# Decoder with linear, cross and top-64 attention, quantised feed-forward and experts

A Trainium2 kernel in raw Bass, and a series of changes to it. Each change is traced through the code, then its result is given.

The kernel runs 16 sequences in two halves, each half as two slots of four sequences, and every engine walks the same `Fori` loops over halves and layers. In each attention core eight blocks pass through a pipeline: Pool spreads keys into `kblk`, the tensor engine writes scores into banks 0 to 3, the scores are copied into one of three `S` slots, Pool subtracts the row maximum into one of two `E` slots, and the scalar engine takes exponentials. In the top-k core the vector engine also finds a threshold `theta` per row and head, with help from the scalar engine's `far` activations, and raises `prob_done` when the weights in `E` are final. The tensor engine then transposes `E` through banks 4 and 5, the scalar engine copies the result to `PT`, and matmuls form the outputs in banks 6 and 7. Counting semaphores such as `s_mm`, `s_out`, `sub_done`, `pt_mm`, `pt_done` and `o_mm` order the hand-overs between engines and the reuse of slots.

## The inputs

The reference program's inputs, by name, type and shape:

~~~text
x: float32 [16, 128, 128]
ctx_1024: float32 [16, 128, 128]
mask_1x1xSxS2_ik0: int32 [1, 1, 128, 128]
L0_attn_Wq: float32 [4, 128, 128]
L0_attn_bq: float32 [4, 128]
L0_attn_Wk: float32 [4, 128, 128]
L0_attn_bk: float32 [4, 128]
L0_attn_Wv: float32 [4, 128, 128]
L0_attn_bv: float32 [4, 128]
L0_attn_Wo: float32 [4, 128, 128]
L0_attn_bo: float32 [4, 128]
L0_attn_W1: float32 [4, 128, 512]
L0_attn_b1: float32 [4, 512]
L0_attn_W2: float32 [4, 512, 128]
L0_attn_b2: float32 [4, 128]
L0_attn_ln1_s: float32 [4, 128]
L0_attn_ln1_b: float32 [4, 128]
L0_attn_ln2_s: float32 [4, 128]
L0_attn_ln2_b: float32 [4, 128]
L0_attn_lnf_s: float32 [128]
L0_attn_lnf_b: float32 [128]
L0_xattn_Wq: float32 [128, 128]
L0_xattn_bq: float32 [128]
L0_xattn_Wk: float32 [128, 128]
L0_xattn_bk: float32 [128]
L0_xattn_Wv: float32 [128, 128]
L0_xattn_bv: float32 [128]
L0_xattn_Wo: float32 [128, 128]
L0_xattn_bo: float32 [128]
L0_ffn_w1: float32 [512, 128]
L0_ffn_conv_w: float32 [512, 1, 3]
L0_ffn_conv_b: float32 [512]
L0_ffn_w2: float32 [128, 512]
L1_attn_w_qkv_w: float32 [384, 128]
L1_attn_w_qkv_b: float32 [384]
L1_attn_w_out_w: float32 [128, 128]
L1_attn_w_out_b: float32 [128]
L1_xattn_wqg: float32 [128]
L1_xattn_bqg: float32 [128]
L1_xattn_wkg: float32 [128]
L1_xattn_bkg: float32 [128]
L1_xattn_wvg: float32 [128]
L1_xattn_bvg: float32 [128]
L1_xattn_wql: float32 [128]
L1_xattn_bql: float32 [128]
L1_xattn_wkl: float32 [128]
L1_xattn_bkl: float32 [128]
L1_xattn_wvl: float32 [128]
L1_xattn_bvl: float32 [128]
L1_xattn_wp: float32 [128]
L1_xattn_bp: float32 [128]
L1_ffn_Wg: float32 [8, 128, 512]
L1_ffn_Wu: float32 [8, 128, 512]
L1_ffn_Wd: float32 [8, 512, 128]
~~~

## The kernel

This version passes the check below. Parts that the changes do not touch are left out, as marked.

~~~python
from contextlib import ExitStack
import numpy as np
import concourse.bass as bass
from concourse import mybir
F32 = mybir.dt.float32
BF16 = mybir.dt.bfloat16
I32 = mybir.dt.int32
ALU = mybir.AluOpType
ACT = mybir.ActivationFunctionType
AX = mybir.AxisListType
P = 128
NSEQ = 16
SLOTS = 2
G = 4
HALVES = NSEQ // (SLOTS * G)
W = G * P
L = 4
H, DH = 16, 8
FH = 512
CH = FH // P
EH, ED = 4, 32
NEXP = 8
TOPK = 64
ROUNDS = TOPK // 8
EPS = 1e-5
EPS_ATTN = 1e-6
RSQRT_DH = float(1.0 / np.sqrt(np.float32(DH)))
MAGIC = 12582912.0
NEG = -1e9 * float(np.sqrt(DH))
TAKEN = -3.0e38
FAR = float(2 ** 100)
NEAR = 16
TSTEPS = 9
VA = DH + 2
LN_IN, LN_A, LN_F, LN_B, LN_C, LN_D, LN_E, LN_M = 0, 1, 2 * L + 1, 2 * L + 2, 2 * L + 3, 2 * L + 4, 2 * L + 5, 2 * L + 6
NLN = 2 * L + 7
TR_A, TR_B, TR_D, TR_M = 0, 2 * L, 2 * L + 1, 2 * L + 2
NTR = 2 * L + 3
NB = SLOTS * G
def decoder(nc, x, ctx, mask, aw, acolA, acolB, arow, w2a, bw, bcol, brow, cw, cconv, dw, dcol, drow,
            erow, ecol, mg, mu, md, ident_d, const_d, pos_d, out):
    stack = ExitStack()
    with stack:
        def sb(name, shape, dt=F32):
            return stack.enter_context(nc.sbuf_tensor(name, shape, dt))
        def sem(name):
            return stack.enter_context(nc.semaphore(name))
        def sems(name):
            return [sem(f"{name}{s}") for s in range(SLOTS)]
        def sbs(name, shape, dt=F32):
            return [sb(f"{name}{s}", shape, dt) for s in range(SLOTS)]
        psum = stack.enter_context(nc.psum_tensor("psum", [P, 8, 512], F32))
        def bank(k, n=1):
            return psum[:, k:k + n, :].rearrange("p a c -> p (a c)")
        def bank4(k):
            return psum[:, k, :].rearrange("p (b c) -> p b c", b=G)
# ... lines 57 to 126 left out
        S = [sb(f"S{i}", [P, H, P]) for i in range(3)]
# ... lines 128 to 141 left out
        E = [sb(f"E{i}", [P, H, P]) for i in range(2)]
        PT = [t[:, :, :].rearrange("p c t -> p (c t)").rearrange("p (h k) -> p h k", h=H) for t in big]
# ... lines 144 to 184 left out
        def nth(s, n):
            return n * SLOTS + (s - (SLOTS - 1))
        def met(eng):
            eng.sem_inc({nc.gpsimd: met_pool, nc.vector: met_dve, nc.sync: met_sp}[eng], 1)
        block = stack.enter_context(nc.Block())
        SL = range(SLOTS)
# ... lines 191 to 198 left out
            def load_x(s, first):
                sp.dma_start(xin[s][:, :, :], xv[:, bass.ds(first, G), :]).then_inc(x_in[s], 16)
            def load_ctx(s, first):
                sp.dma_start(ctxt[s][:, :, :], cv[:, bass.ds(first, G), :]).then_inc(ctx_in[s], 16)
            def layer(t, l):
                return t[bass.ds(l, 1)].rearrange("o p c -> (o p) c")
            def row(l, a, b):
                return arow[bass.ds(l, 1), a * P:b * P].to_broadcast([P, (b - a) * P])
            def load_qkv(l):
                sp.dma_start(wqkv[:, :], layer(aw, l)[:, 0:3 * P]).then_inc(wqkv_in, 16)
                sp.dma_start(colA[:, :], layer(acolA, l)).then_inc(wqkv_in, 16)
                sp.dma_start(rowkv[:, :], row(l, 0, 2)).then_inc(wqkv_in, 16)
            def load_out(l):
                sp.dma_start(wo[:, :], layer(aw, l)[:, 3 * P:4 * P]).then_inc(wo_in, 16)
                sp.dma_start(rowo[:, :], row(l, 2, 3)).then_inc(wo_in, 16)
            def load_up(l):
                sp.dma_start(w1[:, :], layer(aw, l)[:, 4 * P:8 * P]).then_inc(w1_in, 16)
                sp.dma_start(colB[:, :], layer(acolB, l)).then_inc(w1_in, 16)
            def load_down(l):
                sp.dma_start(w2[:, :, :].rearrange("p a c -> p (a c)"), layer(w2a, l)).then_inc(w2_in, 16)
                sp.dma_start(row2[:, :], row(l, 3, 4)).then_inc(w2_in, 16)
            def load_expert(k, e):
                sp.dma_start(wg[k][:, :], layer(mg, e)).then_inc(wexp_in[k], 16)
                sp.dma_start(wu[k][:, :], layer(mu, e)).then_inc(wexp_in[k], 16)
                sp.dma_start(wd[k][:, :, :].rearrange("p a c -> p (a c)"), layer(md, e)).then_inc(wexp_in[k], 16)
# ... lines 224 to 263 left out
        def _(pool):
# ... lines 265 to 270 left out
            pool.dma_start(rowe[:, :, :].rearrange("p a c -> p (a c)"), erow.to_broadcast([P, 10 * P])).then_inc(ew_in, 16)
            pool.dma_start(cole[:, :], ecol).then_inc(ew_in, 16)
            pool.memset(neg_half[:, :], -0.5)
            pool.memset(ones[:, :], 1.0)
            for s in SL:
                pool.memset(vv[s][:, :, P:P + 2], 1.0)
                pool.memset(vaug[s][:, :, :, DH:VA], 1.0)
                pool.memset(cbuf[s][:, :, 0:1], 0.0)
                pool.memset(cbuf[s][:, :, P + 1:P + 2], 0.0)
            pool.memset(zeros[:, :], 0.0).then_inc(preset, 1)
            pool.wait_ge(preset, 1)
            pool.wait_ge(consts_in, 64)
            def ln_rsqrt(s, n):
                pool.wait_ge(ln_var, nth(s, n + 1))
                met(pool)
                pool.tensor_scalar(veps[s][:, :], mv[s][:, :, 1], EPS, None, ALU.add).then_inc(ln_veps, 1)
                pool.wait_ge(ln_veps, nth(s, n + 1))
                pool.tensor_tensor(rstd[s][:, :], veps[s][:, :], neg_half[:, :], ALU.pow).then_inc(ln_rstd, 1)
            def bc(row):
                return row.unsqueeze(1).to_broadcast([P, G, P])
            def core(off, hf, att):
                for b in range(NB + 1):
                    if b < NB:
                        s, c = b // G, b % G
                        if c == 0:
                            pool.wait_ge(pk_done, nth(s, hf * 2 + att + 1))
                        if b >= 2:
                            pool.wait_ge(s_mm, hf * (2 * NB) + (off + b - 1))
                        pool.tensor_tensor(kblk[b % 2][:, :, :],
                                           kT[s][:, c * P:(c + 1) * P].unsqueeze(1).to_broadcast([P, 4, P]),
                                           head_in_quad.unsqueeze(2).to_broadcast([P, 4, P]), ALU.mult).then_inc(kblk_done, 1)
                    if b >= 1:
                        a = b - 1
                        pool.wait_ge(m_done, hf * (2 * NB) + (off + a + 1))
                        if a >= 2:
                            pool.wait_ge(pt_mm, hf * (8 * NB) + 4 * (off + a - 1))
                        pool.tensor_tensor(E[a % 2][:, :, :], S[a % 3][:, :, :],
                                           smax[a % 2][:, :].unsqueeze(2).to_broadcast([P, H, P]), ALU.subtract).then_inc(sub_done, 1)
            with pool.Fori(0, HALVES) as hf:
                n0 = hf * NLN
                for s in SL:
                    ln_rsqrt(s, n0 + LN_IN)
                with pool.Fori(0, L) as l:
                    i = hf * L + l
                    for s in SL:
                        ln_rsqrt(s, n0 + l * 2 + LN_A)
                    for s in SL:
                        pool.wait_ge(k_raw, nth(s, i + 1))
                        met(pool)
                        pool.tensor_scalar(kp[s][:, :, :], kk[s][:, :, :], 0.0, None, ALU.max).then_inc(k_relu, 1)
                    pool.wait_ge(wo_in, i * 32 + 32)
                    for s in SL:
                        pool.tensor_tensor(xb[s][:, :, :], xs[s][:, :, :], bc(rowo[:, :]), ALU.add).then_inc(xbo_done, 1)
                    for s in SL:
                        ln_rsqrt(s, n0 + l * 2 + (LN_A + 1))
                    pool.wait_ge(w2_in, i * 32 + 32)
                    for s in SL:
                        pool.tensor_tensor(xb[s][:, :, :], xs[s][:, :, :], bc(row2[:, :]), ALU.add).then_inc(xb2_done, 1)
                for s in SL:
# ... lines 330 to 362 left out
                for s in SL:
                    pool.wait_ge(e_step[s], hf * 5 + 5)
                    pool.tensor_tensor(ablk[s][:, :, :].rearrange("p a (q e) -> p a q e", q=EH),
                                       seT[s][:, :, :].unsqueeze(2).to_broadcast([P, 2 * G, EH, ED]),
                                       quad_of.unsqueeze(1).unsqueeze(3).to_broadcast([P, 2 * G, EH, ED]), ALU.mult).then_inc(e_blk, 1)
                for s in SL:
                    ln_rsqrt(s, n0 + LN_M)
        @block.scalar
        def _(act):
            def hT_copy(s, m, k, scale=None, bias=None):
                act.wait_ge(hT_mm, nth(s, m + 1))
                if scale is None:
                    act.copy(hT[s][:, :], bank(k)).then_inc(hT_done, 1)
                else:
                    act.activation(hT[s][:, :], bank(k), ACT.Identity, bias=bias, scale=scale).then_inc(hT_done, 1)
            def copy_probs(off, hf, a):
                for g in range(4):
                    act.wait_ge(pt_mm, hf * (8 * NB) + 4 * (off + a) + g + 1)
                    if g == 0 and a >= 2:
                        act.wait_ge(o_mm, hf * (2 * NB) + (off + a - 1))
                    act.copy(PT[a % 2][:, 4 * g:4 * g + 4, :].rearrange("p h k -> p (h k)"), bank(4 + g % 2)).then_inc(pt_done, 1)
            def exponentials(off, hf, a):
                act.wait_ge(sub_done, hf * (2 * NB) + (off + a + 1))
                act.activation(E[a % 2][:, :, :], E[a % 2][:, :, :], ACT.Exp, scale=RSQRT_DH).then_inc(exp_done, 1)
            def core_cross(hf):
                for b in range(NB + 2):
                    if 1 <= b <= NB:
                        exponentials(0, hf, b - 1)
                    if b >= 2:
                        copy_probs(0, hf, b - 2)
            def core_topk(hf):
                for b in range(NB + 2):
                    if b < NB:
                        act.wait_ge(s_mm, hf * (2 * NB) + (NB + b + 1))
                        if b >= 3:
                            act.wait_ge(prob_done, hf * NB + (b - 2))
                        act.copy(S[b % 3][:, :, :].rearrange("p h k -> p (h k)"), bank(0, 4)).then_inc(s_out, 1)
                    if 1 <= b <= NB:
                        exponentials(NB, hf, b - 1)
                    if b < NB:
                        act.wait_ge(t_side, hf * (4 * NB) + 4 * (b + 1))
                        for hd in range(H):
                            ins = act.activation(far[b % 2][:, hd, :], far[b % 2][:, hd, :], ACT.Identity,
                                                 bias=fadd[b % 2][:, hd:hd + 1], scale=fmul[b % 2][:, hd:hd + 1])
                        ins.then_inc(far_done, 1)
                    if b >= 2:
                        copy_probs(NB, hf, b - 2)
            act.wait_ge(preset, 1)
            with act.Fori(0, HALVES) as hf:
                with act.Fori(0, L) as l:
                    i = hf * L + l
                    m = hf * NTR + l * 2
                    act.wait_ge(wqkv_in, i * 48 + 48)
                    for s in SL:
                        hT_copy(s, m, 4 * s, colA[:, 0:1], colA[:, 1:2])
                    for s in SL:
                        act.wait_ge(q_mm, nth(s, i + 1))
                        act.activation(qe[s][:, :], bank(4 * s + 1), ACT.Exp, bias=colA[:, 2:3]).then_inc(q_exp, 1)
                        act.wait_ge(k_raw, nth(s, i + 1))
                        act.activation(ke[s][:, :, :], kk[s][:, :, :], ACT.Exp).then_inc(k_exp, 1)
                    for s in SL:
                        act.wait_ge(atT_mm, nth(s, i + 1))
                        act.copy(atT[s][:, :], bank(4 * s)).then_inc(atT_done, 1)
                    act.wait_ge(w1_in, i * 32 + 32)
                    for s in SL:
                        hT_copy(s, m + 1, 4 * s + 1, colB[:, 0:1], colB[:, 1:2])
                    for c in range(CH):
                        for s in SL:
# ... lines 431 to 433 left out
                for s in SL:
                    act.wait_ge(ctxT_mm, nth(s, hf + 1))
                    act.copy(ctxT[s][:, :], bank(4 * s + 1)).then_inc(ctxT_done, 1)
                for s in SL:
                    hT_copy(s, hf * NTR + TR_B, 4 * s)
                for s in SL:
                    act.wait_ge(pk_mm, nth(s, hf * 2 + 1))
                    act.activation(kT[s][:, :], bank(4 * s + 2), ACT.Identity, bias=catt[0][:, 1:2]).then_inc(pk_done, 1)
                    act.wait_ge(pq_mm, nth(s, hf * 2 + 1))
                    act.activation(qT[s][:, :], bank(4 * s + 1), ACT.Identity, bias=catt[0][:, 0:1]).then_inc(pq_done, 1)
                core_cross(hf)
                for s in SL:
                    act.wait_ge(oT_mm, nth(s, hf * 2 + 1))
                    act.copy(atT[s][:, :], bank(s)).then_inc(oT_done, 1)
                act.wait_ge(cw_in, 32)
                act.wait_ge(wq_done, 1)
                for s in SL:
                    act.wait_ge(c_q1T_mm, nth(s, hf + 1))
                    act.copy(hqT[s][:, :], bank(4 * s).bitcast(BF16)[:, 0:W]).then_inc(c_q1T, 1)
                    act.wait_ge(c_rs_mm, nth(s, hf + 1))
                    act.activation(rsb[s][:, :], bank(4 * s + 1), ACT.Copy, scale=wscale[:, 0:1]).then_inc(c_rs, 1)
# ... lines 455 to 463 left out
                for c in range(CH):
                    for s in SL:
                        act.wait_ge(c_q2T_mm, nth(s, hf * CH + c + 1))
                        act.copy(q2T[s][:, c, :], bank(4 * s + c % 2).bitcast(BF16)[:, 0:W]).then_inc(c_q2T, 1)
                for s in SL:
                    hT_copy(s, hf * NTR + TR_D, 4 * s)
                for s in SL:
                    act.wait_ge(pk_mm, nth(s, hf * 2 + 2))
                    act.activation(kT[s][:, :], bank(4 * s + 2), ACT.Identity, bias=catt[1][:, 1:2]).then_inc(pk_done, 1)
                    act.wait_ge(pq_mm, nth(s, hf * 2 + 2))
                    act.activation(qT[s][:, :], bank(4 * s + 1), ACT.Identity, bias=catt[1][:, 0:1]).then_inc(pq_done, 1)
                for s in SL:
                    act.wait_ge(tmean_mm, nth(s, hf + 1))
                    act.mul(tmean[s][:, :, :].rearrange("p b h -> p (b h)"), bank(4 * s + 1)[:, 0:G * H], 1.0 / P).then_inc(tmean_done, 1)
                core_topk(hf)
                for s in SL:
                    act.wait_ge(oT_mm, nth(s, hf * 2 + 2))
                    act.copy(atT[s][:, :], bank(s)).then_inc(oT_done, 1)
                act.wait_ge(ew_in, 32)
                for s in SL:
                    act.activation(qT[s][:, :], ctxT[s][:, :], ACT.Identity, bias=cole[:, 1:2], scale=cole[:, 0:1]).then_inc(e_v[s], 1)
                    act.activation(kT[s][:, :], ctxT[s][:, :], ACT.Identity, bias=cole[:, 3:4], scale=cole[:, 2:3]).then_inc(e_v[s], 1)
                for s in SL:
                    act.wait_ge(e_sub, nth(s, hf + 1))
# ... lines 488 to 498 left out
                for s in SL:
                    act.wait_ge(y_mm, nth(s, hf + 1))
                    act.copy(sg[s][:, :], bank(s)).then_inc(y_copy, 1)
        @block.tensor
        def _(pe):
            def transposes(dst, src, eye, last_sem):
                for b in range(G):
                    mm = pe.transpose(dst[:, b * P:(b + 1) * P], src[:, b, :], eye)
                mm.then_inc(last_sem, 1)
            def hT_tr(s, n, k):
                pe.wait_ge(ln_h, nth(s, n + 1))
                transposes(bank(k), h[s], ident[:, :], hT_mm)
            def project(att, hf):
                w = watt[att]
                for s in SL:
                    pe.wait_ge(hT_done, nth(s, hf * NTR + ((TR_B, TR_D)[att] + 1)))
                    kvT = ctxT[s] if att == 0 else hT[s]
                    pe.matmul(bank(4 * s + 2), w[:, P:2 * P], kvT[:, :], start=True, stop=True).then_inc(pk_mm, 1)
                    pe.matmul(bank(4 * s + 1), w[:, 0:P], hT[s][:, :], start=True, stop=True).then_inc(pq_mm, 1)
                    for b in range(G):
                        mm = pe.matmul(bank4(4 * s + 3)[:, b, :], kvT[:, b * P:(b + 1) * P], w[:, 2 * P:3 * P], start=True, stop=True)
                    mm.then_inc(pv_mm, 1)
            def mean_scores(hf):
                for s in SL:
                    pe.wait_ge(pq_done, nth(s, hf * 2 + 2))
                    pe.wait_ge(kmean_done, nth(s, hf + 1))
                    for b in range(G):
                        mm = pe.matmul(bank(4 * s + 1)[:, b * H:(b + 1) * H], qT[s][:, b * P:(b + 1) * P], kmean[s][:, b, :], start=True, stop=True)
                    mm.then_inc(tmean_mm, 1)
            def core(off, hf, att):
                probs = exp_done if att == 0 else prob_done
                nprobs = hf * NB if att == 1 else hf * (2 * NB)
                pe.wait_ge(pv_done, nth(SLOTS - 1, hf * 2 + att + 1))
                pe.wait_ge(pq_done, nth(SLOTS - 1, hf * 2 + att + 1))
                if att == 1:
                    pe.wait_ge(tmean_done, nth(SLOTS - 1, hf + 1))
                for b in range(NB + 2):
                    if b < NB:
                        s, c = b // G, b % G
                        n = hf * (2 * NB) + (off + b)
                        pe.wait_ge(kblk_done, n + 1)
                        if b >= 1:
                            pe.wait_ge(s_out, n)
                        for q in range(4):
                            mm = pe.matmul(bank(q), qT[s][32 * q:32 * q + 32, c * P:(c + 1) * P],
                                           kblk[b % 2][32 * q:32 * q + 32, :, :].rearrange("p h k -> p (h k)"), start=True, stop=True)
                        mm.then_inc(s_mm, 1)
                    if att == 1 and 1 <= b <= NB:
                        pe.wait_ge(ok_done, hf * NB + b)
                        pe.matmul(bank(6 + (b - 1) % 2)[:, 200:204], ones[:, :], okq[(b - 1) % 2][:, :], start=True, stop=True).then_inc(bad_mm, 1)
                    if b >= 2:
                        a = b - 2
                        s, c = a // G, a % G
                        n = hf * (2 * NB) + (off + a)
                        pe.wait_ge(probs, nprobs + ((off if att == 0 else 0) + a + 1))
                        for g in range(4):
                            if a >= 1 or g >= 2:
                                pe.wait_ge(pt_done, n * 4 + (g - 1))
                            for j in range(4):
                                mm = pe.transpose(bank(4 + g % 2)[:, j * P:(j + 1) * P], E[a % 2][:, 4 * g + j, :], ident[:, :])
                            mm.then_inc(pt_mm, 1)
                        pe.wait_ge(pt_done, n * 4 + 4)
                        if a >= 2:
                            pe.wait_ge(o_done, n - 1)
                        for hd in range(H):
                            mm = pe.matmul(bank(6 + a % 2)[:, hd * VA:(hd + 1) * VA], PT[a % 2][:, hd, :], vaug[s][:, c, hd, :], start=True, stop=True)
                        mm.then_inc(o_mm, 1)
                for s in SL:
                    pe.wait_ge(o_done, hf * (2 * NB) + (off + G * (s + 1)))
                    transposes(bank(s), at[s], ident[:, :], oT_mm)
                for s in SL:
                    pe.wait_ge(oT_done, nth(s, hf * 2 + att + 1))
                    for b in range(G):
                        mm = pe.matmul(bank4(2 + s)[:, b, :], atT[s][:, b * P:(b + 1) * P], watt[att][:, 3 * P:4 * P], start=True, stop=True)
                    mm.then_inc(ao_mm, 1)
            pe.wait_ge(consts_in, 64)
            pe.wait_ge(preset, 1)
            pe.wait_ge(wq_sem, 2)
            pe.matmul(bank(7)[:, 0:2], ones[:, :], wsum[:, :], start=True, stop=True).then_inc(wsum_mm, 1)
            with pe.Fori(0, HALVES) as hf:
                n0 = hf * NLN
                with pe.Fori(0, L) as l:
                    i = hf * L + l
                    m = hf * NTR + l * 2
                    for s in SL:
                        hT_tr(s, n0 + l * 2 + LN_A, 4 * s)
                    pe.wait_ge(wqkv_in, i * 48 + 48)
                    for s in SL:
# ... lines 587 to 589 left out
                        mm.then_inc(kv_mm, 1)
                        pe.matmul(bank(4 * s + 1), wqkv[:, 0:P], hT[s][:, :], start=True, stop=True).then_inc(q_mm, 1)
                    for s in SL:
                        pe.wait_ge(k_pos, nth(s, i + 1))
# ... lines 594 to 617 left out
                    for c in range(CH):
                        for s in SL:
                            pe.matmul(bank(4 * s + (2, 3, 0, 1)[c]), w1[:, c * P:(c + 1) * P], hT[s][:, :], start=True, stop=True).then_inc(w1_mm, 1)
                    pe.wait_ge(w2_in, i * 32 + 32)
                    for s in SL:
# ... lines 623 to 638 left out
                for s in SL:
                    pe.wait_ge(c_q1, nth(s, hf + 1))
                    transposes(bank(4 * s).bitcast(BF16), hqb[s], identb[:, :], c_q1T_mm)
                    pe.wait_ge(c_diag, nth(s, hf + 1))
                    pe.matmul(bank(4 * s + 1), ones[:, :], yT[s][:, :, :].rearrange("p b t -> p (b t)"), start=True, stop=True).then_inc(c_rs_mm, 1)
                for c in range(CH):
                    for s in SL:
                        if c == 0:
                            pe.wait_ge(c_q1T, nth(s, hf + 1))
                        else:
                            pe.wait_ge(c_deq, nth(s, hf * CH + c))
                        pe.matmul(bank(4 * s + 2), wcq[:, 0, c * P:(c + 1) * P], hqT[s][:, :], start=True, stop=True).then_inc(c_f1_mm, 1)
                    for s in SL:
                        pe.wait_ge(c_conv, nth(s, hf * CH + c + 1))
# ... lines 653 to 696 left out
                with pe.Fori(0, NEXP // 2) as p:
                    e = hf * (NEXP // 2) + p
                    n = e * 16
                    for u in range(16 + 2):
                        if u < 16:
# ... lines 702 to 706 left out
                            pe.matmul(bank(2 + s), wg[k][:, c * P:(c + 1) * P], hT[s][:, :], start=True, stop=True)
                            pe.matmul(bank(4 + s), wu[k][:, c * P:(c + 1) * P], hT[s][:, :], start=True, stop=True).then_inc(gu_mm, 1)
                        if u >= 2:
                            v = u - 2
# ... lines 711 to 723 left out
        def _(dve):
            def layer_norm(s, n, src=None):
                src = xs[s] if src is None else src
                for b in range(G):
                    ins = dve.bn_stats(stats[s][:, b, :], src[:, b, :])
                ins.then_inc(ln_stats, 1)
                dve.wait_ge(ln_stats, nth(s, n + 1))
                met(dve)
                for b in range(G):
                    ins = dve.bn_aggr(mv[s][:, b, :], stats[s][:, b, :])
                ins.then_inc(ln_var, 1)
            def normalize(s, n, src=None):
                src = xs[s] if src is None else src
                dve.wait_ge(ln_rstd, nth(s, n + 1))
                for b in range(G):
                    ins = dve.tensor_scalar(h[s][:, b, :], src[:, b, :], mv[s][:, b, 0:1], rstd[s][:, b:b + 1], ALU.subtract, ALU.mult)
                ins.then_inc(ln_h, 1)
            def ln(n):
                for s in SL:
                    dve.wait_ge(x_upd, nth(s, n))
                    layer_norm(s, n)
                for s in SL:
                    normalize(s, n)
            def values(att, hf):
                for s in SL:
                    dve.wait_ge(pv_mm, nth(s, hf * 2 + att + 1))
                    for b in range(G):
                        ins = dve.tensor_tensor(vaug[s][:, b, :, 0:DH], bank4(4 * s + 3)[:, b, :].rearrange("p (h d) -> p h d", h=H),
                                                ratt[att][:, 0:P].rearrange("p (h d) -> p h d", h=H), ALU.add)
                    ins.then_inc(pv_done, 1)
            def head_outputs(off, hf, a):
                n = hf * (2 * NB) + (off + a)
                dve.wait_ge(o_mm, n + 1)
                o = bank(6 + a % 2)[:, 0:H * VA].rearrange("p (h d) -> p h d", h=H)
                dve.reciprocal(zden[a % 2][:, :], o[:, :, DH]).then_inc(z_done, 1)
                dve.wait_ge(z_done, n + 1)
                dve.tensor_tensor(at[a // G][:, a % G, :].rearrange("p (h d) -> p h d", h=H), o[:, :, 0:DH],
                                  zden[a % 2][:, :].unsqueeze(2).to_broadcast([P, H, DH]), ALU.mult).then_inc(o_done, 1)
            def above_mean(hf, b):
                t, s, c = b % 2, b // G, b % G
                k = hf * (4 * NB) + 4 * b
                if c == 0:
                    dve.wait_ge(tmean_done, nth(s, hf + 1))
                dve.wait_ge(s_out, hf * (2 * NB) + (NB + b + 1))
                for hd in range(H):
                    ins = dve.tensor_scalar(far[t][:, hd, :], S[b % 3][:, hd, :], tmean[s][:, c, hd:hd + 1], 0.0, ALU.is_ge, ALU.add,
                                            accum_out=cnt[t][:, hd:hd + 1])
                ins.then_inc(t_side, 1)
                dve.wait_ge(t_side, k + 1)
                dve.tensor_scalar(above[t][:, :], cnt[t][:, :], float(TOPK), None, ALU.is_ge)
                dve.tensor_scalar(okd[t][:, :], cnt[t][:, :], -1.0, TOPK - 0.5, ALU.mult, ALU.add)
                dve.tensor_scalar(dist[t][:, :], cnt[t][:, :], TOPK - 0.5, None, ALU.subtract).then_inc(t_side, 1)
                dve.wait_ge(t_side, k + 2)
                dve.tensor_tensor(dist[t][:, :], dist[t][:, :], okd[t][:, :], ALU.max)
                dve.tensor_scalar(ngr[t][:, :], above[t][:, :], -2.0, 1.0, ALU.mult, ALU.add)
                dve.tensor_scalar(fmul[t][:, :], above[t][:, :], -2.0 * FAR, FAR, ALU.mult, ALU.add)
                dve.tensor_scalar(fadd[t][:, :], above[t][:, :], FAR, None, ALU.mult).then_inc(t_side, 1)
                dve.wait_ge(t_side, k + 3)
                dve.tensor_scalar(okd[t][:, :], dist[t][:, :], NEAR - 1.0, None, ALU.is_le)
                dve.tensor_tensor(hit[t][:, :, :], half_count.unsqueeze(1).to_broadcast([P, H, NEAR]),
                                  dist[t][:, :].unsqueeze(2).to_broadcast([P, H, NEAR]), ALU.is_equal).then_inc(t_side, 1)
            def short_way(hf, b):
                t = b % 2
                k = (hf * NB + b) * TSTEPS
                dve.wait_ge(far_done, hf * NB + (b + 1))
                for hd in range(H):
                    ins = dve.scalar_tensor_tensor(Wk[:, hd, :], S[b % 3][:, hd, :], ngr[t][:, hd:hd + 1], far[t][:, hd, :], ALU.mult, ALU.subtract)
                ins.then_inc(t_step, 1)
                dve.wait_ge(t_step, k + 1)
                met(dve)
                for hd in range(H):
                    ins = dve.max(near[:, hd, 0:8], Wk[:, hd, :])
                ins.then_inc(t_step, 1)
                dve.wait_ge(t_step, k + 2)
                met(dve)
                for hd in range(H):
                    ins = dve.match_replace(Wk[:, hd, :], near[:, hd, 0:8], Wk[:, hd, :], TAKEN)
                ins.then_inc(t_step, 1)
                dve.wait_ge(t_step, k + 3)
# ... lines 803 to 811 left out
                dve.tensor_tensor(theta[t][:, :], picked[:, :], ngr[t][:, :], ALU.mult)
                dve.tensor_tensor(same[:, :, :], near[:, :, :], picked[:, :].unsqueeze(2).to_broadcast([P, H, NEAR]), ALU.is_equal).then_inc(t_step, 1)
                dve.wait_ge(t_step, k + 7)
                dve.tensor_reduce(okh[t][:, :], same[:, :, :], AX.X, ALU.add).then_inc(t_step, 1)
                dve.wait_ge(t_step, k + 8)
                dve.scalar_tensor_tensor(okh[t][:, :], okh[t][:, :], 1.0, okd[t][:, :], ALU.is_equal, ALU.mult).then_inc(t_step, 1)
                dve.wait_ge(t_step, k + 9)
                dve.tensor_reduce(okq[t][:, :], okh[t][:, :].rearrange("p (q j) -> p q j", j=4), AX.X, ALU.add).then_inc(ok_done, 1)
            def long_way(b, q):
                heads = range(4 * q, 4 * q + 4)
# ... lines 822 to 832 left out
            def keep_from_theta(b, heads):
                for hd in heads:
                    dve.scalar_tensor_tensor(E[b % 2][:, hd, :], S[b % 3][:, hd, :], theta[b % 2][:, hd:hd + 1], E[b % 2][:, hd, :], ALU.is_ge, ALU.mult)
            def weights(hf, b):
                t = b % 2
                n = hf * NB + b
                dve.wait_ge(bad_mm, n + 1)
                dve.tensor_scalar(bad[t][0:1, 0:4], bank(6 + t)[0:1, 200:204], -1.0, float(4 * P), ALU.mult, ALU.add)
                dve.tensor_reduce(settled_f[t][0:1, 0:1], bank(6 + t)[0:1, 200:204], AX.X, ALU.add).then_inc(bad_done, 1)
# ... lines 842 to 857 left out
                dve.sem_inc(prob_done, 1)
            def residual(att, hf, n):
                for s in SL:
                    dve.wait_ge(ao_mm, nth(s, hf * 2 + att + 1))
                    dve.wait_ge(xba_done[s], hf * 3 + (1, 3)[att])
                    dve.tensor_tensor(xs[s][:, :, :], bank4(2 + s), xb[s][:, :, :], ALU.add).then_inc(x_upd, 1)
            def act_scales(s, n):
                dve.wait_ge(c_step[s], n + 1)
                dve.tensor_scalar(amax[s][:, :], amax[s][:, :], 1e-5, None, ALU.max).then_inc(c_step[s], 1)
                dve.wait_ge(c_step[s], n + 2)
                dve.reciprocal(asc[s][:, :], amax[s][:, :]).then_inc(c_step[s], 1)
                dve.wait_ge(c_step[s], n + 3)
                dve.tensor_scalar(asc[s][:, :], asc[s][:, :], 127.0, None, ALU.mult).then_inc(c_step[s], 1)
# ... lines 871 to 874 left out
            for k in range(2):
                dve.tensor_reduce(wsum[:, k:k + 1], wc_raw[:, k, :], AX.X, ALU.add, apply_absolute_value=True).then_inc(wq_sem, 1)
            dve.wait_ge(wsum_mm, 1)
            dve.tensor_scalar(wscale[:, :], bank(7)[:, 0:2], 1.0 / (P * FH), 1e-5, ALU.mult, ALU.max).then_inc(wq_sem, 1)
# ... lines 879 to 883 left out
            dve.wait_ge(wq_sem, 6)
            dve.tensor_scalar(wc_raw[:, :, :], wc_raw[:, :, :], MAGIC, 1.0, ALU.subtract, ALU.min).then_inc(wq_sem, 1)
            dve.wait_ge(wq_sem, 7)
            dve.tensor_scalar(wcq[:, :, :], wc_raw[:, :, :], -1.0, None, ALU.max).then_inc(wq_done, 1)
# ... lines 888 to 890 left out
            with dve.Fori(0, HALVES) as hf:
# ... lines 892 to 900 left out
                with dve.Fori(0, L) as l:
# ... lines 902 to 904 left out
                    for s in SL:
                        dve.wait_ge(kv_mm, nth(s, i + 1))
                        kv = bank(4 * s + 2, 2).rearrange("p (b c) -> p b c", b=G)
                        dve.tensor_tensor(kk[s][:, :, :], kv[:, :, 0:P], rowkv[:, 0:P].unsqueeze(1).to_broadcast([P, G, P]), ALU.add).then_inc(k_raw, 1)
                        dve.tensor_tensor(vv[s][:, :, 0:P], kv[:, :, P:2 * P], rowkv[:, P:2 * P].unsqueeze(1).to_broadcast([P, G, P]), ALU.add).then_inc(v_raw, 1)
                        dve.wait_ge(q_exp, nth(s, i + 1))
                        dve.tensor_scalar(qT[s][:, :], bank(4 * s + 1), colA[:, 2:3], 0.0, ALU.add, ALU.max).then_inc(q_relu, 1)
                    for s in SL:
                        dve.wait_ge(k_exp, nth(s, i + 1))
                        dve.wait_ge(k_relu, nth(s, i + 1))
                        dve.scalar_tensor_tensor(kp[s][:, :, :], ke[s][:, :, :], 1.0, kp[s][:, :, :], ALU.min, ALU.add).then_inc(k_pos, 1)
                        dve.wait_ge(q_relu, nth(s, i + 1))
                        dve.scalar_tensor_tensor(qT[s][:, :], qe[s][:, :], 1.0, qT[s][:, :], ALU.min, ALU.add).then_inc(q_pos, 1)
                    for s in SL:
                        dve.wait_ge(kvs_mm, nth(s, i + 1))
                        kv = bank(4 * s, 2).rearrange("p (b c) -> p b c", b=G)
                        dve.tensor_tensor(kvs[s][:, :, 0:P], kv[:, :, 0:P], same_head.unsqueeze(1).to_broadcast([P, G, P]), ALU.mult)
                        dve.tensor_tensor(kvs[s][:, :, P:P + H], kv[:, :, P:P + 1].to_broadcast([P, G, H]),
                                          head_of.unsqueeze(1).to_broadcast([P, G, H]), ALU.mult).then_inc(kv_sum, 1)
                    for s in SL:
                        dve.wait_ge(lin_mm, nth(s, i + 1))
# ... lines 926 to 930 left out
                        dve.tensor_tensor(at[s][:, :, :].rearrange("p b (h d) -> p b h d", h=H), o[:, :, 0:P].rearrange("p b (h d) -> p b h d", h=H),
                                          den[s][:, :, :].unsqueeze(3).to_broadcast([P, G, H, DH]), ALU.mult).then_inc(lin_done, 1)
                    for s in SL:
                        dve.wait_ge(wo_mm, nth(s, i + 1))
# ... lines 935 to 942 left out
                for s in SL:
                    dve.wait_ge(ln_h, nth(s, n0 + (LN_F + 1)))
                    dve.tensor_tensor(h[s][:, :, :], h[s][:, :, :], rowf[:, 0:P].unsqueeze(1).to_broadcast([P, G, P]), ALU.mult).then_inc(f_scaled[s], 1)
                    dve.wait_ge(f_scaled[s], hf * 2 + 1)
                    dve.tensor_tensor(h[s][:, :, :], h[s][:, :, :], rowf[:, P:2 * P].unsqueeze(1).to_broadcast([P, G, P]), ALU.add).then_inc(f_scaled[s], 1)
                    dve.wait_ge(f_scaled[s], hf * 2 + 2)
                    dve.tensor_tensor(xs[s][:, :, :], xin[s][:, :, :], h[s][:, :, :], ALU.add).then_inc(x_upd, 1)
# ... lines 950 to 955 left out
                for b in range(NB + 2):
                    if b < NB:
                        n = hf * (2 * NB) + b
                        dve.wait_ge(s_mm, n + 1)
                        if b == 0:
                            dve.wait_ge(s_preset, hf * 3 + 3)
                        if b >= 2:
                            dve.wait_ge(sub_done, n - 1)
                        met(dve)
                        dve.copy_predicated(S[b % 3][:, :, :], maskt[:, :].unsqueeze(1).to_broadcast([P, H, P]),
                                            bank(0, 4).rearrange("p (h k) -> p h k", h=H)).then_inc(s_out, 1)
                        dve.wait_ge(s_out, n + 1)
                        dve.tensor_reduce(smax[b % 2][:, :], S[b % 3][:, :, :], AX.X, ALU.max).then_inc(m_done, 1)
# ... lines 969 to 1082 left out
def kernel(x, ctx_1024, mask_1x1xSxS2_ik0, **w):
    import concourse.bacc as _bacc
    from concourse.bass_utils import run_bass_kernel_spmd as _run
    def a(name):
        return np.asarray(w[name])
    def rows(*vs):
        return np.concatenate([np.asarray(v).reshape(1, -1) for v in vs], axis=1)
    def cols(*vs):
        return np.stack([np.asarray(v).reshape(-1) for v in vs], axis=1)
    def chunked(m):
        m = m.reshape(m.shape[:-2] + (CH, P, m.shape[-1]))
        return np.moveaxis(m, -3, -2).reshape(m.shape[:-3] + (P, CH * m.shape[-1]))
# ... lines 1095 to 1128 left out
    for name, v in ins.items():
        v = np.ascontiguousarray(v)
        arrays[f"in_{name}"] = v
        args.append(nc.dram_tensor(f"in_{name}", v.shape, mybir.dt.from_np(v.dtype), kind="ExternalInput").ap())
    out = nc.dram_tensor("out_x", (NSEQ, P, P), F32, kind="ExternalOutput").ap()
# ... lines 1134 to 1137 left out
~~~

## The check

Each version is built for the chip and then run in the instruction-level simulator with its race detector on. The run must end, and the outputs must be finite and agree with the reference within bounds. A version can fail by a data race (a PSUM bank conflict among them), a semaphore race, a deadlock, NaN or inf, wrong values, a read of memory that it has not written, or a refusal by the build. The simulator fills memory that was never written with NaN and refuses most reads of bytes that still belong to an earlier tile.

## Change 1, to the kernel above

~~~diff
--- before.py
+++ after.py
@@ -391,12 +391,15 @@
                     if b >= 2:
                         copy_probs(0, hf, b - 2)
             def core_topk(hf):
+                def scores_out(b):
+                    act.wait_ge(s_mm, hf * (2 * NB) + (NB + b + 1))
+                    if b >= 3:
+                        act.wait_ge(prob_done, hf * NB + (b - 2))
+                    act.copy(S[b % 3][:, :, :].rearrange("p h k -> p (h k)"), bank(0, 4)).then_inc(s_out, 1)
+                scores_out(0)
                 for b in range(NB + 2):
-                    if b < NB:
-                        act.wait_ge(s_mm, hf * (2 * NB) + (NB + b + 1))
-                        if b >= 3:
-                            act.wait_ge(prob_done, hf * NB + (b - 2))
-                        act.copy(S[b % 3][:, :, :].rearrange("p h k -> p (h k)"), bank(0, 4)).then_inc(s_out, 1)
+                    if b >= 2:
+                        copy_probs(NB, hf, b - 2)
                     if 1 <= b <= NB:
                         exponentials(NB, hf, b - 1)
                     if b < NB:
@@ -405,8 +408,8 @@
                             ins = act.activation(far[b % 2][:, hd, :], far[b % 2][:, hd, :], ACT.Identity,
                                                  bias=fadd[b % 2][:, hd:hd + 1], scale=fmul[b % 2][:, hd:hd + 1])
                         ins.then_inc(far_done, 1)
-                    if b >= 2:
-                        copy_probs(NB, hf, b - 2)
+                    if b + 1 < NB:
+                        scores_out(b + 1)
             act.wait_ge(preset, 1)
             with act.Fori(0, HALVES) as hf:
                 with act.Fori(0, L) as l:
~~~

In `core_topk` on the scalar engine, the score copy becomes `scores_out`, issued for block 0 before the loop and for `b + 1` at the end of each iteration, and `copy_probs` moves ahead of `exponentials`. Two things are to be checked: whether `prob_done` for block `b - 2` can be reached before `exponentials` of `b - 1` and the `far` activations of `b`, and whether `scores_out` overwrites only finished `S` slots.

At `b = 2` the score copies of blocks 0 to 2, `exponentials` of 0 and the `far` activations of 0 and 1 stand ahead of `copy_probs` for block 0. Its transposes follow `ok_done` of block 1, whose `short_way` waits for `far_done` of 1, and `prob_done` of block 0. `keep_from_theta` reads `theta[b % 2]`, and `short_way` of `b + 2` rewrites that slot on the same queue, so block 0 is weighed before `short_way` of 2, the step that waits for the `far` activations of 2. `exponentials` of 1 fills `E[1]`; block 0 uses `E[0]`. Neither of the two steps now behind `copy_probs` is needed.

`scores_out(b + 1)` takes the `S` slot of block `b - 2`. Its count `hf * NB + (b - 1)` covers blocks 0 to `b - 2`, so the vector engine's reads are over. Pool's read raised `sub_done`, which `exponentials` of `b - 2` awaited one iteration earlier. The scores it copies follow the transposes of `b - 2`, whose `copy_probs` is already ahead in the scalar queue.

Verdict: it passes the check.

Result: the version passed the check.

## Change 2, to the kernel above

This one passes the check and is taken as given; some later changes start from it.

~~~diff
--- before.py
+++ after.py
@@ -532,37 +532,43 @@
                 pe.wait_ge(pq_done, nth(SLOTS - 1, hf * 2 + att + 1))
                 if att == 1:
                     pe.wait_ge(tmean_done, nth(SLOTS - 1, hf + 1))
+                def scores(b):
+                    s, c = b // G, b % G
+                    n = hf * (2 * NB) + (off + b)
+                    pe.wait_ge(kblk_done, n + 1)
+                    if b >= 1:
+                        pe.wait_ge(s_out, n)
+                    for q in range(4):
+                        mm = pe.matmul(bank(q), qT[s][32 * q:32 * q + 32, c * P:(c + 1) * P],
+                                       kblk[b % 2][32 * q:32 * q + 32, :, :].rearrange("p h k -> p (h k)"), start=True, stop=True)
+                    mm.then_inc(s_mm, 1)
+                def outputs(a):
+                    s, c = a // G, a % G
+                    n = hf * (2 * NB) + (off + a)
+                    pe.wait_ge(probs, nprobs + ((off if att == 0 else 0) + a + 1))
+                    for g in range(4):
+                        if a >= 1 or g >= 2:
+                            pe.wait_ge(pt_done, n * 4 + (g - 1))
+                        for j in range(4):
+                            mm = pe.transpose(bank(4 + g % 2)[:, j * P:(j + 1) * P], E[a % 2][:, 4 * g + j, :], ident[:, :])
+                        mm.then_inc(pt_mm, 1)
+                    pe.wait_ge(pt_done, n * 4 + 4)
+                    if a >= 2:
+                        pe.wait_ge(o_done, n - 1)
+                    for hd in range(H):
+                        mm = pe.matmul(bank(6 + a % 2)[:, hd * VA:(hd + 1) * VA], PT[a % 2][:, hd, :], vaug[s][:, c, hd, :], start=True, stop=True)
+                    mm.then_inc(o_mm, 1)
+                def settled_rows(b):
+                    pe.wait_ge(ok_done, hf * NB + (b + 1))
+                    pe.matmul(bank(6 + b % 2)[:, 200:204], ones[:, :], okq[b % 2][:, :], start=True, stop=True).then_inc(bad_mm, 1)
+                scores(0)
                 for b in range(NB + 2):
-                    if b < NB:
-                        s, c = b // G, b % G
-                        n = hf * (2 * NB) + (off + b)
-                        pe.wait_ge(kblk_done, n + 1)
-                        if b >= 1:
-                            pe.wait_ge(s_out, n)
-                        for q in range(4):
-                            mm = pe.matmul(bank(q), qT[s][32 * q:32 * q + 32, c * P:(c + 1) * P],
-                                           kblk[b % 2][32 * q:32 * q + 32, :, :].rearrange("p h k -> p (h k)"), start=True, stop=True)
-                        mm.then_inc(s_mm, 1)
+                    if b + 1 < NB:
+                        scores(b + 1)
+                    if b >= 2:
+                        outputs(b - 2)
                     if att == 1 and 1 <= b <= NB:
-                        pe.wait_ge(ok_done, hf * NB + b)
-                        pe.matmul(bank(6 + (b - 1) % 2)[:, 200:204], ones[:, :], okq[(b - 1) % 2][:, :], start=True, stop=True).then_inc(bad_mm, 1)
-                    if b >= 2:
-                        a = b - 2
-                        s, c = a // G, a % G
-                        n = hf * (2 * NB) + (off + a)
-                        pe.wait_ge(probs, nprobs + ((off if att == 0 else 0) + a + 1))
-                        for g in range(4):
-                            if a >= 1 or g >= 2:
-                                pe.wait_ge(pt_done, n * 4 + (g - 1))
-                            for j in range(4):
-                                mm = pe.transpose(bank(4 + g % 2)[:, j * P:(j + 1) * P], E[a % 2][:, 4 * g + j, :], ident[:, :])
-                            mm.then_inc(pt_mm, 1)
-                        pe.wait_ge(pt_done, n * 4 + 4)
-                        if a >= 2:
-                            pe.wait_ge(o_done, n - 1)
-                        for hd in range(H):
-                            mm = pe.matmul(bank(6 + a % 2)[:, hd * VA:(hd + 1) * VA], PT[a % 2][:, hd, :], vaug[s][:, c, hd, :], start=True, stop=True)
-                        mm.then_inc(o_mm, 1)
+                        settled_rows(b - 1)
                 for s in SL:
                     pe.wait_ge(o_done, hf * (2 * NB) + (off + G * (s + 1)))
                     transposes(bank(s), at[s], ident[:, :], oT_mm)
~~~

## Change 3, on top of change 2

~~~diff
--- before.py
+++ after.py
@@ -289,23 +289,25 @@
             def bc(row):
                 return row.unsqueeze(1).to_broadcast([P, G, P])
             def core(off, hf, att):
-                for b in range(NB + 1):
-                    if b < NB:
-                        s, c = b // G, b % G
-                        if c == 0:
-                            pool.wait_ge(pk_done, nth(s, hf * 2 + att + 1))
-                        if b >= 2:
-                            pool.wait_ge(s_mm, hf * (2 * NB) + (off + b - 1))
-                        pool.tensor_tensor(kblk[b % 2][:, :, :],
-                                           kT[s][:, c * P:(c + 1) * P].unsqueeze(1).to_broadcast([P, 4, P]),
-                                           head_in_quad.unsqueeze(2).to_broadcast([P, 4, P]), ALU.mult).then_inc(kblk_done, 1)
-                    if b >= 1:
-                        a = b - 1
-                        pool.wait_ge(m_done, hf * (2 * NB) + (off + a + 1))
-                        if a >= 2:
-                            pool.wait_ge(pt_mm, hf * (8 * NB) + 4 * (off + a - 1))
-                        pool.tensor_tensor(E[a % 2][:, :, :], S[a % 3][:, :, :],
-                                           smax[a % 2][:, :].unsqueeze(2).to_broadcast([P, H, P]), ALU.subtract).then_inc(sub_done, 1)
+                def spread(b):
+                    s, c = b // G, b % G
+                    if c == 0:
+                        pool.wait_ge(pk_done, nth(s, hf * 2 + att + 1))
+                    if b >= 2:
+                        pool.wait_ge(s_mm, hf * (2 * NB) + (off + b - 1))
+                    pool.tensor_tensor(kblk[b % 2][:, :, :],
+                                       kT[s][:, c * P:(c + 1) * P].unsqueeze(1).to_broadcast([P, 4, P]),
+                                       head_in_quad.unsqueeze(2).to_broadcast([P, 4, P]), ALU.mult).then_inc(kblk_done, 1)
+                for b in range(2):
+                    spread(b)
+                for b in range(NB):
+                    pool.wait_ge(m_done, hf * (2 * NB) + (off + b + 1))
+                    if b >= 2:
+                        pool.wait_ge(pt_mm, hf * (8 * NB) + 4 * (off + b - 1))
+                    pool.tensor_tensor(E[b % 2][:, :, :], S[b % 3][:, :, :],
+                                       smax[b % 2][:, :].unsqueeze(2).to_broadcast([P, H, P]), ALU.subtract).then_inc(sub_done, 1)
+                    if b + 2 < NB:
+                        spread(b + 2)
             with pool.Fori(0, HALVES) as hf:
                 n0 = hf * NLN
                 for s in SL:
@@ -391,14 +393,19 @@
                     if b >= 2:
                         copy_probs(0, hf, b - 2)
             def core_topk(hf):
+                def scores_out(b):
+                    act.wait_ge(s_mm, hf * (2 * NB) + (NB + b + 1))
+                    if b >= 3:
+                        act.wait_ge(prob_done, hf * NB + (b - 2))
+                    act.copy(S[b % 3][:, :, :].rearrange("p h k -> p (h k)"), bank(0, 4)).then_inc(s_out, 1)
+                scores_out(0)
                 for b in range(NB + 2):
-                    if b < NB:
-                        act.wait_ge(s_mm, hf * (2 * NB) + (NB + b + 1))
-                        if b >= 3:
-                            act.wait_ge(prob_done, hf * NB + (b - 2))
-                        act.copy(S[b % 3][:, :, :].rearrange("p h k -> p (h k)"), bank(0, 4)).then_inc(s_out, 1)
                     if 1 <= b <= NB:
                         exponentials(NB, hf, b - 1)
+                    if b + 1 < NB:
+                        scores_out(b + 1)
+                    if b >= 2:
+                        copy_probs(NB, hf, b - 2)
                     if b < NB:
                         act.wait_ge(t_side, hf * (4 * NB) + 4 * (b + 1))
                         for hd in range(H):
~~~

Pool's `core` is rewritten around `spread`, and in `core_topk` `scores_out(b + 1)` and a `copy_probs` call for block `b - 2` are placed between `exponentials` and the `far` activations. Two things are to be checked: whether the `prob_done` wait in `scores_out(b + 1)` can be met before `far_done` of block `b`, and whether `pt_done` rises exactly four times per block, as the tensor engine counts it.

At `b = 2`, `scores_out(3)` waits for `prob_done` of block 0. That weighing reads `theta[0]`, which `short_way` of block 2 rewrites on the same queue, so it stands ahead of the wait for `far_done` of 2. The tensor engine issues `scores(3)` before `outputs(0)`. The first place holds.

One `copy_probs` call raises `pt_done` four times. The diff adds a call, and the call after `ins.then_inc(far_done, 1)` stays, so each block raises it eight times. For block 0, `pe.wait_ge(pt_done, n * 4 + 4)` passes on the first call, and 16 matmuls begin to read `PT[0]`. The second call waits for `pt_mm` at `hf * 64 + 33`, long reached, and skips `o_mm` because `a` is 0. The `far` activations between cannot wait on block 0's outputs: in the version it starts from they precede its only copy.

So the `g = 0` copy writes `PT[0]` heads 0 to 3 unordered with the matmul reading head 0: a data race. The surplus `pt_done` also loosens block 1's waits, which come later.

Verdict: it fails with a data race.

Result: the version failed with a data race.

~~~text
RaceCondition: Single-core race (core 0)
WRITE(big0) without proper synchronization with prior op READ(big0) which is PE instruction #901, but this WRITE is only synchronized with PE instructions through #900.
Prior Instruction I-2709 :  PE Matmult wait:S[pt_done]>=R[PE_tmp_2706] out=[dt.float32@psum_set+3072:[[4096, 128], [1, 10]]] in=[dt.float32@vaug0_set:[[640, 128], [1, 10]], dt.float32@big0_set:[[2048, 128], [1, 128]]] start_tensor_calc=True stop_tensor_calc=True tile_size=(128, 128) tile_position=(0, 0) 
Current Instruction I-1228 : ACT TensorCopy wait:S[pt_mm]>=R[Activation_tmp_1192] out=[dt.float32@big0_set:[[2048, 128], [1, 512]]] in=[dt.float32@psum_set+2048:[[4096, 128], [1, 512]]]  update:S[pt_done]++1
~~~

## Change 4, on top of change 2

~~~diff
--- before.py
+++ after.py
@@ -289,23 +289,25 @@
             def bc(row):
                 return row.unsqueeze(1).to_broadcast([P, G, P])
             def core(off, hf, att):
-                for b in range(NB + 1):
-                    if b < NB:
-                        s, c = b // G, b % G
-                        if c == 0:
-                            pool.wait_ge(pk_done, nth(s, hf * 2 + att + 1))
-                        if b >= 2:
-                            pool.wait_ge(s_mm, hf * (2 * NB) + (off + b - 1))
-                        pool.tensor_tensor(kblk[b % 2][:, :, :],
-                                           kT[s][:, c * P:(c + 1) * P].unsqueeze(1).to_broadcast([P, 4, P]),
-                                           head_in_quad.unsqueeze(2).to_broadcast([P, 4, P]), ALU.mult).then_inc(kblk_done, 1)
-                    if b >= 1:
-                        a = b - 1
-                        pool.wait_ge(m_done, hf * (2 * NB) + (off + a + 1))
-                        if a >= 2:
-                            pool.wait_ge(pt_mm, hf * (8 * NB) + 4 * (off + a - 1))
-                        pool.tensor_tensor(E[a % 2][:, :, :], S[a % 3][:, :, :],
-                                           smax[a % 2][:, :].unsqueeze(2).to_broadcast([P, H, P]), ALU.subtract).then_inc(sub_done, 1)
+                def spread(b):
+                    s, c = b // G, b % G
+                    if c == 0:
+                        pool.wait_ge(pk_done, nth(s, hf * 2 + att + 1))
+                    if b >= 2:
+                        pool.wait_ge(s_mm, hf * (2 * NB) + (off + b - 1))
+                    pool.tensor_tensor(kblk[b % 2][:, :, :],
+                                       kT[s][:, c * P:(c + 1) * P].unsqueeze(1).to_broadcast([P, 4, P]),
+                                       head_in_quad.unsqueeze(2).to_broadcast([P, 4, P]), ALU.mult).then_inc(kblk_done, 1)
+                for b in range(2):
+                    spread(b)
+                for b in range(NB):
+                    pool.wait_ge(m_done, hf * (2 * NB) + (off + b + 1))
+                    if b >= 2:
+                        pool.wait_ge(pt_mm, hf * (8 * NB) + 4 * (off + b - 1))
+                    pool.tensor_tensor(E[b % 2][:, :, :], S[b % 3][:, :, :],
+                                       smax[b % 2][:, :].unsqueeze(2).to_broadcast([P, H, P]), ALU.subtract).then_inc(sub_done, 1)
+                    if b + 2 < NB:
+                        spread(b + 2)
             with pool.Fori(0, HALVES) as hf:
                 n0 = hf * NLN
                 for s in SL:
@@ -391,22 +393,25 @@
                     if b >= 2:
                         copy_probs(0, hf, b - 2)
             def core_topk(hf):
+                def scores_out(b):
+                    act.wait_ge(s_mm, hf * (2 * NB) + (NB + b + 1))
+                    if b >= 3:
+                        act.wait_ge(prob_done, hf * NB + (b - 2))
+                    act.copy(S[b % 3][:, :, :].rearrange("p h k -> p (h k)"), bank(0, 4)).then_inc(s_out, 1)
+                scores_out(0)
                 for b in range(NB + 2):
-                    if b < NB:
-                        act.wait_ge(s_mm, hf * (2 * NB) + (NB + b + 1))
-                        if b >= 3:
-                            act.wait_ge(prob_done, hf * NB + (b - 2))
-                        act.copy(S[b % 3][:, :, :].rearrange("p h k -> p (h k)"), bank(0, 4)).then_inc(s_out, 1)
                     if 1 <= b <= NB:
                         exponentials(NB, hf, b - 1)
+                    if b + 1 < NB:
+                        scores_out(b + 1)
+                    if b >= 2:
+                        copy_probs(NB, hf, b - 2)
                     if b < NB:
                         act.wait_ge(t_side, hf * (4 * NB) + 4 * (b + 1))
                         for hd in range(H):
                             ins = act.activation(far[b % 2][:, hd, :], far[b % 2][:, hd, :], ACT.Identity,
                                                  bias=fadd[b % 2][:, hd:hd + 1], scale=fmul[b % 2][:, hd:hd + 1])
                         ins.then_inc(far_done, 1)
-                    if b >= 2:
-                        copy_probs(NB, hf, b - 2)
             act.wait_ge(preset, 1)
             with act.Fori(0, HALVES) as hf:
                 with act.Fori(0, L) as l:
~~~

Pool's `core` is rewritten around `spread`, and `core_topk` now issues `exponentials(b - 1)`, `scores_out(b + 1)`, `copy_probs(b - 2)` and then the `far` activations of `b`. Two things are to be checked: whether the `prob_done` waited for by `scores_out(b + 1)` and `copy_probs` can be reached before `far_done` of block `b`, and whether `spread(b + 2)` writes `kblk[b % 2]` only after its last readers.

At `b = 2` the scalar queue runs `exponentials` of 1, `scores_out(3)`, `copy_probs` of 0, then the `far` activations of 2. `scores_out(3)` needs `prob_done` at `hf * 8 + 1`, and the transposes that `copy_probs` of 0 copies need the same count. Block 0's weighing takes `far` and `exponentials` of 0, both ahead, and `bad_mm` from `settled_rows(0)`, issued before `scores(3)`. On the vector queue it precedes `short_way` of 2, which rewrites `theta[0]` and is what waits for `far_done` of 2. No wait points forward.

`spread(b + 2)` waits for `s_mm` at `hf * 16 + off + b + 1`. The last of block `b`'s four score matmuls raises that count, and the Trainium skill's page "TensorE: Matmul & The Clock Gate" says matmuls end in program order, so all four reads of `kblk[b % 2]` are over. `spread(3)` directly follows the subtraction of block 1, which `exponentials` of 1 has already awaited through `sub_done`, so `scores(3)` gets its `kblk` ahead of `outputs(0)`.

Verdict: it passes the check.

Result: the version passed the check.

## Change 5, on top of change 2

~~~diff
--- before.py
+++ after.py
@@ -391,22 +391,25 @@
                     if b >= 2:
                         copy_probs(0, hf, b - 2)
             def core_topk(hf):
+                def scores_out(b):
+                    act.wait_ge(s_mm, hf * (2 * NB) + (NB + b + 1))
+                    if b >= 3:
+                        act.wait_ge(prob_done, hf * NB + (b - 2))
+                    act.copy(S[b % 3][:, :, :].rearrange("p h k -> p (h k)"), bank(0, 4)).then_inc(s_out, 1)
+                scores_out(0)
                 for b in range(NB + 2):
-                    if b < NB:
-                        act.wait_ge(s_mm, hf * (2 * NB) + (NB + b + 1))
-                        if b >= 3:
-                            act.wait_ge(prob_done, hf * NB + (b - 2))
-                        act.copy(S[b % 3][:, :, :].rearrange("p h k -> p (h k)"), bank(0, 4)).then_inc(s_out, 1)
                     if 1 <= b <= NB:
                         exponentials(NB, hf, b - 1)
+                    if b + 1 < NB:
+                        scores_out(b + 1)
+                    if b >= 2:
+                        copy_probs(NB, hf, b - 2)
                     if b < NB:
                         act.wait_ge(t_side, hf * (4 * NB) + 4 * (b + 1))
                         for hd in range(H):
                             ins = act.activation(far[b % 2][:, hd, :], far[b % 2][:, hd, :], ACT.Identity,
                                                  bias=fadd[b % 2][:, hd:hd + 1], scale=fmul[b % 2][:, hd:hd + 1])
                         ins.then_inc(far_done, 1)
-                    if b >= 2:
-                        copy_probs(NB, hf, b - 2)
             act.wait_ge(preset, 1)
             with act.Fori(0, HALVES) as hf:
                 with act.Fori(0, L) as l:
~~~

In `core_topk` on the scalar engine, the score copy becomes `scores_out`, issued one block ahead, and it and `copy_probs` now precede the `far` activations of block `b`. Two things are to be checked: whether the `s_mm` and `prob_done` waits of `scores_out(b + 1)` can be met before `far_done` of block `b`, and whether that `prob_done` count covers every reader of `S[(b + 1) % 3]`.

Take `b = 4`: the scalar queue runs `exponentials` of 3, `scores_out(5)`, `copy_probs` of 2, then the `far` activations of 4. `scores_out(5)` needs `s_mm` at `hf * 16 + 14`. The tensor engine issues `scores(5)` before `outputs(2)`; it needs `s_out` of 4, copied one iteration earlier, and `kblk` of 5, which Pool writes right after the subtraction that `exponentials` of 3 awaited. `scores_out(5)` also needs `prob_done` at `hf * 8 + 3`, the weighing of block 2. `settled_rows(2)` precedes `scores(5)`, `far` and `exponentials` of 2 are ahead, and the weighing stands before `short_way` of 4, which rewrites `theta[0]`. `far_done` of 4 is not needed.

`S[5 % 3]` is `S[2]`, last filled by block 2. Pool's subtraction reads it and raises `sub_done`, awaited by `exponentials` of 2 earlier in this queue. On the vector engine `above_mean`, the row maximum, `short_way` and `keep_from_theta` or `long_way` read it; the last two write the `E` that the tensor engine takes only after `prob_done`. A count of 3 covers blocks 0, 1 and 2.

Verdict: it passes the check.

Result: the version passed the check.

## Change 6, to the kernel above

~~~diff
--- before.py
+++ after.py
@@ -778,7 +778,6 @@
                 dve.tensor_scalar(ngr[t][:, :], above[t][:, :], -2.0, 1.0, ALU.mult, ALU.add)
                 dve.tensor_scalar(fmul[t][:, :], above[t][:, :], -2.0 * FAR, FAR, ALU.mult, ALU.add)
                 dve.tensor_scalar(fadd[t][:, :], above[t][:, :], FAR, None, ALU.mult).then_inc(t_side, 1)
-                dve.wait_ge(t_side, k + 3)
                 dve.tensor_scalar(okd[t][:, :], dist[t][:, :], NEAR - 1.0, None, ALU.is_le)
                 dve.tensor_tensor(hit[t][:, :, :], half_count.unsqueeze(1).to_broadcast([P, H, NEAR]),
                                   dist[t][:, :].unsqueeze(2).to_broadcast([P, H, NEAR]), ALU.is_equal).then_inc(t_side, 1)
~~~

In `above_mean`, the vector engine's wait for `t_side` to reach `k + 3` is removed, so the instructions writing `okd` and `hit` follow those before them directly. Two things are to be checked: whether the `dist` written by the `ALU.max` instruction is ordered before its reads for `okd` and `hit`, and whether the scalar engine's `t_side` wait still guarantees that `far`, `fmul` and `fadd` are written.

`above_mean` raises `t_side` four times per block: to `k + 1` with the last `far` compare, `k + 2` with the first `dist`, `k + 3` with `fadd` and `k + 4` with `hit`. The `ALU.max` instruction writes `dist[t]` after the wait for `k + 2` and carries no increment; `ngr`, `fmul` and `fadd` follow. The `okd` instruction then reads `dist[t]`, and the last value the queue waited for is `k + 2`, reached before that write. No semaphore orders the read after the write, which is a data race already at block 0; `hit` repeats it one instruction later.

The Trainium skill's page "VectorE: DVE Perf Modes" says a same-engine read after a write is unsafe without a semaphore, but that one intervening operation removed the stale read. Three intervene here, so a stale value need not show on the chip, but the race detector still finds no semaphore between the write and the read.

The scalar engine waits for `hf * (4 * NB) + 4 * (b + 1)`, which is `k + 4` and so includes `fadd`'s own increment; `far` and `fmul` are ahead of it on a strict FIFO queue. That place holds, and `dist` decides.

Verdict: it fails with a data race.

Result: the version failed with a data race.

~~~text
RaceCondition: Single-core race (core 0)
READ(dist0) without proper synchronization with prior op WRITE(dist0) which is DVE instruction #580, but this READ is only synchronized with DVE instructions through #579.
Prior Instruction I-4102 : DVE TensorTensor wait:S[t_side]>=R[DVE_tmp_4099] out=[dt.float32@dist0_set:[[16, 128], [1, 16]]] in=[dt.float32@dist0_set:[[16, 128], [1, 16]], dt.float32@okd0_set:[[16, 128], [1, 16]]] op=AluOpType.max 
Current Instruction I-4106 : DVE TensorScalarPtr out=[dt.float32@okd0_set:[[16, 128], [1, 16]]] in=[dt.float32@dist0_set:[[16, 128], [1, 16]], 15] op0=AluOpType.is_le reverse0=False op1=AluOpType.bypass reverse1=False apply_transpose=False is_tensor_scalar_addr=False is_scalar_tensor_tensor=False is_tensor_tensor_scan=False negate_second_output=False 
Prior Instruction Traceback:
  File 
~~~
